# A change to a kernel

A Trainium2 kernel in raw Bass. Each change is traced through the code before it is run; then its result is given, and at the end why.

## The inputs

The reference program's inputs, by name, type and shape:

~~~text
x: float32 [8192, 128]
adj: float32 [8192, 8192]
L0_gnn_gcn_w: float32 [128, 128]
L0_gnn_gcn_b: float32 [128]
L0_gnn_ln_g: float32 [128]
L0_gnn_ln_b: float32 [128]
L0_gnn_w_in: float32 [128, 512]
L0_gnn_conv_w: float32 [256, 4]
L0_gnn_conv_b: float32 [256]
L0_gnn_w_xp: float32 [256, 40]
L0_gnn_w_dt: float32 [8, 256]
L0_gnn_b_dt: float32 [256]
L0_gnn_A_log: float32 [256, 16]
L0_gnn_D_skip: float32 [256]
L0_gnn_w_out: float32 [256, 128]
L0_ffn_W_ih: float32 [512, 128]
L0_ffn_W_hh: float32 [512, 128]
L0_ffn_b_ih: float32 [512]
L0_ffn_b_hh: float32 [512]
L0_ffn_W_lin: float32 [2, 128]
L0_ffn_b_lin: float32 [2]
L0_ffn_fw_att: float32 [1, 128]
L0_ffn_bw_att: float32 [1, 128]
~~~

## The kernel

This version passes the check below. Parts that the changes do not touch are left out, as marked.

~~~python
from contextlib import ExitStack
import numpy as np
import concourse.bass as bass
from concourse import mybir
N = 8192
D = 128
P = 128
CH = 512
NC = N // CH
BLK = N // P
PB = 4
PIECES = BLK // PB
RING = 4
XG = 16
GB = BLK // XG
DIRECT = NC - 3
DI = 256
HV = DI // P
DS = 16
TAPS = 4
HALO = TAPS - 1
DR = 8
BC = 2 * DS
XPW = 3 * BC + DR
SEG = 32
WARM = 32
NSEG = N // SEG
SPC = CH // SEG
HS = NSEG // 2
BG = 2
EPS = 1e-5
TOL = 2.0 ** -21
LN_EXP = "natural_log_exp_and_others"
PARTS = 3
WSIZE = dict(gcn=D, w_in=2 * DI, w_xp=HV * XPW, w_dt=DI, w_out=HV * D, w_ih=4 * D, w_hh=4 * D)
# ... lines 36 to 39 left out
WTOT = _o
VSIZE = dict(gcn_b=1, ln_g=1, ln_b=1, conv_b=HV, conv_w=HV * TAPS, b_dt=HV, d_skip=HV, fw=1, bw=1,
# ... lines 42 to 46 left out
VTOT = _o
SHARED = [("gcn", 0.5, "pre"), ("cen", 1, "pre"), ("var", 2, "pre"), ("xc0", 4, "pre"), ("xc1", 4.5, "pre"),
          ("z0", 5.5, "pre"), ("z1", 6.5, "pre"), ("dbc", 9, "pre"), ("dt0", 10, "pre"), ("dt1", 10.5, "pre"),
          ("out", 11.5, "post"), ("pcen", 12.5, "post"), ("pvar", 13.5, "post")]
LATE = 4
O_SHARED = 9
POOL_HC = (1, 3, 8, 10)
POOL_OUT = (11, 12, 13, 14, 15)
DVE_OUT = tuple(i for i in range(NC) if i not in POOL_OUT)
OUT_BEFORE_CHECK = 6
OUT_ORDER = (0, 1, 11, 2, 3, 12, 4, 5, 13, 6, 7, 14, 8, 9, 15, 10)
C_LOAD = {0: 1, 2: 3, 6: 8, 8: 10}
PRE_STEPS = sum(s[2] == "pre" for s in SHARED)
POST_STEPS = sum(s[2] == "post" for s in SHARED)
def shared_index(step, k, pre, post):
    if isinstance(k, int):
        before = PRE_STEPS * (min(k, NC + 1) - 1) + POST_STEPS * max(0, k - 3)
    else:
        before = (PRE_STEPS + POST_STEPS) * k - (PRE_STEPS + 3 * POST_STEPS)
    names = [s[0] for s in SHARED if (pre and s[2] == "pre") or (post and s[2] == "post")]
    return before + names.index(step)
def drains(k):
    return isinstance(k, int) and k >= NC
def pvar_late(k):
    return 3 <= k < NC
def planned(k, s, stage):
    late = dict(pre=8, post=12)[stage]
    if not drains(k) or s < late:
        return s
    return None if s == late else s - 1
def wait(eng, sem, value):
    if not (isinstance(value, int) and value <= 0):
        eng.wait_ge(sem, value)
def hc_count(cs, n, on_pool):
    per = len(POOL_HC) if on_pool else DS - len(POOL_HC)
    if isinstance(cs, int) and cs >= NC - 2:
        assert on_pool
        return per * (NC - 2) + DS * (cs - (NC - 2)) + n + 1
    return per * cs + sum((m in POOL_HC) == on_pool for m in range(n + 1))
def late_row(cs, n):
    return DS * (cs - (NC - 2)) + n
def build(nc, adj_t, x_rows, x_t, weights, vectors, lstm_bias, out_t):
    F32, BF, I32 = mybir.dt.float32, mybir.dt.bfloat16, mybir.dt.int32
    ALU, ACT, AX = mybir.AluOpType, mybir.ActivationFunctionType, mybir.AxisListType
    x1_dram = nc.dram_tensor("x1_scratch", (NC, P, CH), F32, kind="Internal").ap()
    c_dram = nc.dram_tensor("c_scratch", (NC, DS, CH), F32, kind="Internal").ap()
    xl_dram = nc.dram_tensor("xl_scratch", (NC, P, CH), F32, kind="Internal").ap()
    ctx = ExitStack()
    with ctx:
        def sb(name, shape, dt=F32):
            return ctx.enter_context(nc.sbuf_tensor(name, shape, dt))
        def sem(name):
            return ctx.enter_context(nc.semaphore(name))
# ... lines 100 to 111 left out
        less_one = sb("less_one", [P, 1])
# ... lines 113 to 121 left out
        WORK = 29 * 1024 + 128
        work = sb("work", [P, WORK])
        at = [0]
        def carve(n):
            a = at[0]
            at[0] += n
            assert at[0] <= WORK, at[0]
            return work[:, a:a + n]
        def halves(ap):
            return ap.rearrange("p (h t) -> p h t", h=HV)
# ... lines 132 to 150 left out
        wa, wb, wc, wd = (halves(carve(W2)) for _ in range(4))
# ... lines 152 to 155 left out
        def by_token(ap):
            return ap.rearrange("p h (s t) -> p h s t", s=SPC)
        def by_step(ap):
            return ap.rearrange("p h (t s) -> p h s t", s=SPC)
        sq_rows = work[:, 0:GB * D].rearrange("p (b d) -> p b d", d=D)
        stat = work[:, 4096:4096 + 4 * BLK].rearrange("p (k b) -> p k b", k=4)
        at[0] = 0
# ... lines 163 to 165 left out
        at[0] = late_only
# ... lines 167 to 190 left out
        at[0] = pre_only
        o_in = [carve(N // BG).rearrange("p (c t) -> p c t", c=NC // BG) for _ in range(BG)]
        def last_sum(i, k):
            return (final[:, i, :].rearrange("p (t s) -> p t s", s=SPC),
                    k[:, i * SPC:(i + 1) * SPC].unsqueeze(1).broadcast_to([P, SEG, SPC]))
        def by_chunk_seg(ap):
            return ap.rearrange("p (c s) -> p c s", s=SPC)
        def W(name, lo=0, hi=None):
            o = WOFF[name]
            return w_sb[:, o + lo:o + (WSIZE[name] if hi is None else hi)]
        def V(name, i=0):
            return v_sb[:, VOFF[name] + i:VOFF[name] + i + 1]
        bank = [ctx.enter_context(nc.psum_tensor(f"bank{i}", [P, CH], F32)) for i in range(8)]
# ... lines 204 to 210 left out
        def shared_bank(name, k, pre, post):
            turn = shared_index(name, k, pre, post) - shared_index("gcn", k, True, True) if k == NC else 0
            return (shared, c_bank[0])[turn % 2]
# ... lines 214 to 220 left out
        def sems(names):
            return [sem(n) for n in names.split()]
# ... lines 223 to 237 left out
        cen_ready, pool_hc_done = sems("cen_ready pool_hc_done")
        halo_ready, tap_ready, tap_done, u_ready, sz_ready = sems("halo_ready tap_ready tap_done u_ready sz_ready")
        high_ready, r1_ready, mid_rounded, mid_ready, low_ready = sems("high_ready r1_ready mid_rounded mid_ready low_ready")
        pos_dt, exp_dt, one_dt, log_dt = sems("pos_dt exp_dt one_dt log_dt")
        less_dt = sem("less_dt")
        rem_dt, sum_dt, dt_ready, dtu_ready = sems("rem_dt sum_dt dt_ready dtu_ready")
        b_ready, c_ready, da_ready, dbu_done = sems("b_ready c_ready da_ready dbu_done")
        scan_done, state_saved, hc_done, y_added = sems("scan_done state_saved hc_done y_added")
# ... lines 246 to 259 left out
        def iterations(step):
            def flags(k):
                return k < NC, 1 <= k <= NC, 2 <= k <= NC + 1, 3 <= k <= NC + 2
            for k in range(NC + 3):
                step(k, k % 2, *flags(k))
        def wait_hc(eng, cs, n):
            if n < 0:
                cs, n = cs - 1, n + DS
            if isinstance(cs, int) and cs < 0:
                return
            if n in POOL_HC or (isinstance(cs, int) and cs >= NC - 2):
                eng.wait_ge(pool_hc_done, hc_count(cs, n, True))
            else:
                eng.wait_ge(hc_done, hc_count(cs, n, False))
        def make_xl(eng, ops, k):
            eng.wait_ge(prstd_ready, k - 2)
            if isinstance(k, int) and k - 3 >= DIRECT:
                dest = xls[:, k - 3, :]
                eng.wait_ge(adj_used, PIECES * NC)
            else:
                dest = xlc
                wait(eng, xl_stored, 16 * (k - 3))
            ops.tensor_tensor(out=dest, in0=xd, in1=prs, op=ALU.mult).then_inc(xl_ready, 1)
            if isinstance(k, int) and k - 3 >= DIRECT:
                eng.wait_ge(xl_ready, k - 2)
                ops.memset(xls[0:1, k - 3, :], 1.0).then_inc(xl_last if k == NC + 2 else xl_one, 1)
        @block.sync
        def _(sp):
            def load_x(g):
                cols = slice(g * GB * D, (g + 1) * GB * D)
                sp.dma_start(xh[:, cols], x_rows[:, cols]).then_inc(x_in[g], 16)
            load_x(0)
            def load_rows():
                sp.wait_ge(ones_stored, 16)
                sp.wait_ge(xl_stored, 16 * DIRECT)
                sp.dma_start(xls[:, 0:DIRECT, :], xl_dram[0:DIRECT].rearrange("c p t -> p c t")).then_inc(xls_in, 16)
            def step(k, par, adj, pre, scan, post):
                if k == 2:
                    sp.wait_ge(consts_ready, 1)
# ... lines 299 to 303 left out
                if scan and drains(k):
# ... lines 305 to 309 left out
                    for n in range(DS if k == NC else DS - 1):
# ... lines 311 to 314 left out
                        if i >= LATE:
                            sp.wait_ge(pool_hc_done, len(POOL_HC) * (NC - 2) + i - LATE + 1)
                        sp.dma_start(c_late[i % LATE], c_dram[k - 2, n:n + 1, :].broadcast_to([P, CH])).then_inc(c_late_in[i % LATE], 16)
                if adj:
# ... lines 319 to 357 left out
        def _(pe):
            def fold_bias():
                pe.wait_ge(fold_ready, 6)
                pe.wait_ge(bias_loaded, 16)
                nc.tensor.matmul(shared[:, :], less_first[:, :], W("w_ih"), start=True, stop=False)
                nc.tensor.matmul(shared[:, :], first_row[:, :], bias_rows, start=False, stop=True).then_inc(folded, 1)
                pe.wait_ge(w_ih_ready, 1)
            def step(k, par, adj, pre, scan, post):
                if isinstance(k, int) and k == 1:
                    pe.wait_ge(consts_in, 32)
# ... lines 368 to 371 left out
                def shared_step(name, k=k, pre=pre, post=post):
                    i = shared_index(name, k, pre, post)
                    wait(pe, shared_read, i - 1 if k == NC and name in ("xc1", "z0", "z1", "dbc", "dt1", "out") else i)
                    if k == NC and name == "cen":
                        pe.wait_ge(hc_done, hc_count(NC - 3, DS - 1, False))
                    place = shared_bank(name, k, pre, post)
                    out = place[:, :]
# ... lines 379 to 414 left out
                def spread(bank_, ready, row, n, rows=bc_parts[par]):
                    nc.tensor.matmul(bank_[n % 2][:, :], sel[:, row * P:(row + 1) * P],
                                     rows[:, :], start=True, stop=True).then_inc(ready, 1)
                def spread_c(n):
                    if drains(k):
                        pe.wait_ge(hc_done, hc_count(NC - 3, DS - 1, False))
                    elif n in POOL_HC:
                        return
                    elif n >= 2:
                        wait(pe, hc_done, hc_count(cs, n - 2, False))
                    elif not (isinstance(cs, int) and cs == 0):
                        pe.wait_ge(hc_done, hc_count(cs - 1, DS + n - 2, False))
                    spread(c_bank, c_ready, DS + n, 0 if drains(k) else n)
                def spread_b(s):
# ... lines 429 to 440 left out
                def mid_slot(s):
                    shared_steps(s, 0.5)
                    if not drains(k):
                        spread_b(s)
# ... lines 445 to 457 left out
                def o_input(c):
# ... lines 459 to 462 left out
                    else:
# ... lines 464 to 467 left out
                        if c >= O_SHARED + 3:
                            pe.wait_ge(o_saved, c - 2)
                    nc.tensor.matmul(o_bank[c][:, :], W("w_ih", 3 * D, 4 * D), xls[:, c, :], start=True, stop=True).then_inc(o_made, 1)
                def shared_steps(s, part, stages=("pre",) if k == NC else ("pre", "post")):
                    for name, slot, stage in SHARED:
                        if stage not in stages:
                            continue
                        now = planned(k, s, stage)
                        if now is not None and slot == now + part and (pre if stage == "pre" else post):
                            if name != "pvar" or not pvar_late(k):
                                shared_step(name)
# ... lines 479 to 537 left out
            def inputs(t, b):
                return xls[:, b * (NC // 2):(b + 1) * (NC // 2), bass.ds(t * SPC, SPC)]
            def input_part(t, tau_par, b, alone=False):
                for q in range(3):
                    last = nc.tensor.matmul(cell_gates[b][tau_par][:, q * HS:(q + 1) * HS], W("w_ih", q * D, (q + 1) * D),
                                            inputs(t, b), start=(q == 0), stop=alone and q == 2, skip_group_check=True)
                if alone:
                    last.then_inc(gates_ready, 1)
            def o_alone(t, b):
                nc.tensor.matmul(out_gate[b][:, 0:HS], W("w_ih", 3 * D, 4 * D), inputs(t, b), start=True,
                                 stop=True).then_inc(out_gate_ready, 1)
            def out_part(t, b, placed):
                pe.wait_ge(o_placed, placed)
                nc.tensor.matmul(out_gate[b][:, 0:HS], W("w_hh", 3 * D, 4 * D), hs[:, t, b * HS:(b + 1) * HS],
                                 start=False, stop=True, skip_group_check=True).then_inc(out_gate_ready, 1)
            def o_late(c):
                if c < NC - 1:
                    pe.wait_ge(xl_one, c - DIRECT + 1)
                pe.wait_ge(o_saved, c - 1)
                nc.tensor.matmul(o_bank[c][:, :], W("w_ih", 3 * D, 4 * D), xls[:, c, :], start=True, stop=True).then_inc(o_made, 1)
            def hidden_part(t, tau_par, b, done, first=False):
                if not first:
                    pe.wait_ge(hid_ready, done)
                for q in range(3):
                    last = nc.tensor.matmul(cell_gates[b][tau_par][:, q * HS:(q + 1) * HS], W("w_hh", q * D, (q + 1) * D),
                                            hs[:, t, b * HS:(b + 1) * HS],
                                            start=False, stop=(q == 2), skip_group_check=True)
                last.then_inc(gates_ready, 1)
                out_part(t, b, done)
            def logits(u, q, earlier):
                pe.wait_ge(wsel_ready, earlier + u + 1)
                nc.tensor.matmul(l_bank[q][:, 0:NSEG], wlin, hs[:, u + 1, :], start=True, stop=True).then_inc(logit_ready, 1)
            def two_steps(t, done, first, last_pair, from_zero=False, earlier=None):
                for e in range(2):
                    for b in range(2):
                        if not (from_zero and e == 0):
                            hidden_part(t + e, e, b, done + 2 * (t + e) + (b - 1), first and e == 0)
                        if earlier is not None and b == 1 and not (first and e == 0):
                            logits(t + (e - 1), 1 - e, earlier)
                        if not (last_pair and e == 1):
                            input_part(t + e + 1, 1 - e, b)
            def run_steps(begin, done, from_zero=False, earlier=None):
                two_steps(begin, done, True, False, from_zero, earlier)
                with pe.Fori(begin + 2, SEG - 3, 2) as t:
                    two_steps(t, done, False, False, False, earlier)
                two_steps(SEG - 2, done, False, True, False, earlier)
            pe.wait_ge(o_saved, O_SHARED + 3)
            for b in range(2):
                if b == 0:
                    input_part(SEG - WARM, 0, b, True)
                    o_alone(SEG - WARM, b)
                    o_late(NC - 2)
                else:
                    pe.wait_ge(xl_one, NC - DIRECT - 1)
                    pe.wait_ge(xl_last, 1)
                    input_part(SEG - WARM, 0, b, True)
                    o_alone(SEG - WARM, b)
                    o_late(NC - 1)
            run_steps(SEG - WARM, -2 * (SEG - WARM), from_zero=True)
            for b in range(2):
                input_part(0, 0, b)
            with pe.While(lambda: pe.snap(go_on)):
# ... lines 600 to 604 left out
                pe.wait_ge(agree_ready, pn + 1)
                nc.tensor.matmul(count_ps, ones_w[:, :], agree, start=True, stop=True).then_inc(agree_sum, 1)
                for b in range(2):
                    input_part(0, 0, b)
# ... lines 609 to 613 left out
        def _(act):
# ... lines 615 to 617 left out
            for g in range(XG):
# ... lines 619 to 623 left out
                act.wait_ge(row_var, g + 1)
                nc.scalar.activation(stat[:, 2, blk], stat[:, 1, blk], ACT.Ln,
                                     bias=eps[:, :], scale=1.0 / D).then_inc(row_ln, 1)
                act.wait_ge(row_ln, g + 1)
                nc.scalar.activation(stat[:, 3, blk], stat[:, 2, blk], ACT.Exp,
# ... lines 629 to 632 left out
            def step(k, par, adj, pre, scan, post):
                cs, q = k - 2, 1 - par
                def written(name):
                    act.wait_ge(shared_written, shared_index(name, k, pre, post) + 1)
                def from_bank(name):
                    return shared_bank(name, k, pre, post)
                def pre_part(s):
                    if s == 0:
                        written("gcn")
                        nc.scalar.activation(ht, from_bank("gcn")[:, :], ACT.Relu, bias=V("gcn_b")).then_inc(shared_read, 1)
                    if s == 1:
                        written("cen")
                        nc.scalar.activation(sq, from_bank("cen")[:, :], ACT.Square).then_inc(squared, 1)
                        nc.scalar.activation(ht, from_bank("cen")[:, :], ACT.Copy).then_inc(shared_read, 1)
                    if s == 2:
                        written("var")
                        wait(act, xl_ready, k - 3)
                        nc.scalar.activation(rs, from_bank("var")[:, :], ACT.Ln, bias=eps[:, :]).then_inc(ln_ready, 1)
                        act.wait_ge(ln_ready, k)
                        nc.scalar.activation(from_bank("var")[:, :], rs, ACT.Exp, scale=-0.5).then_inc(rstd_ready, 1)
                    if s == 3:
                        act.wait_ge(shared_read, shared_index("var", k, pre, post) + 1)
                        nc.scalar.activation(ht, ht, ACT.Identity, bias=V("ln_b"), scale=V("ln_g")).then_inc(h_ready, 1)
                    def tap(i, dest):
                        for h in range(HV):
                            if i == 0:
                                last = nc.scalar.activation(dest[:, h, :], xc[q][:, h, i:i + CH], ACT.Identity,
                                                            bias=V("conv_b", h), scale=V("conv_w", h * TAPS + i))
                            else:
                                last = nc.scalar.activation(dest[:, h, :], xc[q][:, h, i:i + CH], ACT.Copy,
                                                            scale=V("conv_w", h * TAPS + i))
                        last.then_inc(tap_ready, 1)
                    if s == 4:
                        for h in range(HV):
                            written(f"xc{h}")
                            nc.scalar.activation(xc[q][:, h, HALO:HALO + CH], from_bank(f"xc{h}")[:, :], ACT.Copy).then_inc(shared_read, 1)
                        act.wait_ge(shared_read, shared_index("xc1", k, pre, post) + 1)
                        act.wait_ge(halo_ready, k)
                        tap(0, wd)
                    if s == 5:
                        tap(1, wa)
                        nc.scalar.activation(xc[1 - q][:, :, 0:HALO], xc[q][:, :, CH:CH + HALO], ACT.Copy).then_inc(halo_ready, 1)
                    if s in (6, 7):
                        h = s - 6
                        if post and h == 0:
                            act.wait_ge(y_ready, k - 2)
                        written(f"z{h}")
                        nc.scalar.activation(sz[q][:, h, :], from_bank(f"z{h}")[:, :], ACT.Copy).then_inc(shared_read, 1)
                    if s == 6:
                        tap(2, wb)
                        tap(3, wc)
                    if s == 8:
                        act.wait_ge(tap_done, HALO * k)
                        nc.scalar.activation(u[q], wd, ACT.Silu).then_inc(u_ready, 1)
                        act.wait_ge(shared_read, shared_index("z1", k, pre, post) + 1)
                        nc.scalar.activation(sz[q], sz[q], ACT.Silu).then_inc(sz_ready, 1)
                        act.preload_act_table_set(LN_EXP)
                    if s == 9:
                        written("dbc")
                        wait(act, c_stored, 16 * (k - 1))
                        nc.scalar.activation(dbc[0:XPW, :], from_bank("dbc")[0:XPW, :], ACT.Copy).then_inc(shared_read, 1)
                        act.wait_ge(shared_read, shared_index("dbc", k, pre, post) + 1)
                        act.dma_start(c_dram[k - 1], dbc[DS:2 * DS, :]).then_inc(c_stored, 16)
                        nc.scalar.activation(bc_parts[q][:, :], dbc[0:PARTS * BC, :], ACT.Copy).then_inc(high_ready, 1)
                    if s == 10:
                        for h in range(HV):
                            written(f"dt{h}")
                            nc.scalar.activation(wa[:, h, :], from_bank(f"dt{h}")[:, :], ACT.Relu, bias=V("b_dt", h)).then_inc(pos_dt, 1)
                            nc.scalar.activation(wb[:, h, :], from_bank(f"dt{h}")[:, :], ACT.Abs, bias=V("b_dt", h)).then_inc(shared_read, 1)
                    if s == 11:
                        act.wait_ge(shared_read, shared_index("dt1", k, pre, post) + 1)
                        nc.scalar.activation(wb, wb, ACT.Exp, scale=-1.0).then_inc(exp_dt, 1)
                        act.wait_ge(exp_dt, k)
                        nc.scalar.activation(wc, wb, ACT.Identity, bias=1.0).then_inc(one_dt, 1)
                        act.wait_ge(one_dt, k)
                        nc.scalar.activation(wd, wc, ACT.Ln).then_inc(log_dt, 1)
                        act.wait_ge(log_dt, k)
                        nc.scalar.activation(wc, wc, ACT.Identity, bias=less_one[:, :]).then_inc(less_dt, 1)
                    if s == 12:
                        act.wait_ge(r1_ready, k)
                        nc.scalar.activation(bc_mid[:, :], r1[0:PARTS * BC, :], ACT.Copy).then_inc(mid_rounded, 1)
                        act.wait_ge(mid_rounded, k)
                        nc.scalar.activation(bc_parts[q][BC:2 * BC, :], bc_mid[BC:2 * BC, :], ACT.Copy).then_inc(mid_ready, 1)
                def post_part(s):
                    if s == 0:
                        for h in range(HV):
                            last = nc.scalar.activation(yv[:, h, :], u[q][:, h, :], ACT.Copy, scale=V("d_skip", h))
                        last.then_inc(skip_ready, 1)
                    if s == 13:
                        act.wait_ge(shared_read, shared_index("out", k, pre, post) + 1)
                        act.dma_start(x1_dram[k - 3], x1c).then_inc(x1_stored, 16)
                        wait(act, xl_ready, k - 3)
                        written("pcen")
                        nc.scalar.activation(psq, from_bank("pcen")[:, :], ACT.Square).then_inc(psq_ready, 1)
                        nc.scalar.activation(xd, from_bank("pcen")[:, :], ACT.Copy).then_inc(shared_read, 1)
                    if s == 14 and not pvar_late(k):
                        post_deviation(k, pre, post)
                def post_deviation(k, pre, post, parts=(0, 1)):
                    i = shared_index("pvar", k, pre, post)
                    if 0 in parts:
                        act.wait_ge(shared_written, i + 1)
                        nc.scalar.activation(prs, shared_bank("pvar", k, pre, post)[:, :], ACT.Ln, bias=eps[:, :]).then_inc(shared_read, 1)
                    if 1 in parts:
                        act.wait_ge(shared_read, i + 1)
                        nc.scalar.activation(prs, prs, ACT.Exp, scale=-0.5).then_inc(prstd_ready, 1)
                def save_o(c):
                    act.wait_ge(o_made, c + 1)
                    if c == 0:
                        act.wait_ge(dtu_ready, NC)
                        act.wait_ge(c_stored, 16 * NC)
                    nc.scalar.activation(o_in[c // (NC // BG)][:, c % (NC // BG), :], o_bank[c][:, :], ACT.Copy).then_inc(o_saved, 1)
                def load_c(n):
                    i = POOL_HC.index(n)
                    b = (len(POOL_HC) * par + i) % 2
                    act.wait_ge(c_stored, 16 * (cs + 1))
                    wait(act, pool_hc_done, hc_count(cs, n, True) - 2)
                    act.dma_start(c_rows[b], c_dram[cs, n:n + 1, :].broadcast_to([P, CH])).then_inc(c_row_in[b], 16)
                def save_state(c, n):
                    act.wait_ge(scan_done, HV * DS * c + HV * (n + 1))
                    nc.scalar.activation(hstate[:, HV * n:HV * n + HV], hb[n % 2][:, :, CH - 1],
                                         ACT.Copy).then_inc(state_saved, 1)
                for s in range(16):
                    if pre and s == 0:
# ... lines 756 to 760 left out
                    if s == 0 and pvar_late(k - 1):
                        post_deviation(k - 1, True, True, (0,))
                    if scan:
                        if s == 0:
                            act.wait_ge(dt_ready, cs + 1)
                        for h in range(HV):
                            wait(act, scan_done, HV * DS * cs + (HV * (s - 1) + h + 1))
                            nc.scalar.activation(da[h], dt[par][:, h, :], ACT.Exp,
                                                 scale=a_neg[:, h * DS + s:h * DS + s + 1]).then_inc(da_ready, 1)
                        if s > 0:
                            save_state(cs, s - 1)
                        elif not (isinstance(k, int) and k == 2):
                            save_state(cs - 1, DS - 1)
                    if k == NC + 1 and 3 <= s < 3 + O_SHARED:
                        save_o(s - 3)
                    if s == 0 and pvar_late(k - 1):
                        post_deviation(k - 1, True, True, (1,))
                    if scan and not drains(k) and s in C_LOAD:
                        load_c(C_LOAD[s])
                    if pre:
                        pre_part(planned(k, s, "pre"))
                    if post:
                        post_part(planned(k, s, "post"))
                    if k == NC + 2 and s == 1:
                        for c in range(O_SHARED, O_SHARED + 3):
# ... lines 786 to 795 left out
            def save_o_late(c):
                act.wait_ge(o_made, c + 1)
                nc.scalar.activation(o_in[1][:, c - NC // BG, :], o_bank[c][:, :], ACT.Copy).then_inc(o_saved, 1)
            def place_o(t, b):
                nc.scalar.activation(out_gate[b][:, 0:HS], o_in[b][:, :, bass.ds(t * SPC, SPC)], ACT.Copy).then_inc(o_placed, 1)
            def cell_step(t, e, done, following, opening=False):
                for b in range(2):
# ... lines 803 to 808 left out
                    if opening:
                        if b == 1:
                            save_o_late(NC - 2)
                            save_o_late(NC - 1)
                        act.wait_ge(o_saved, NC // BG if b == 0 else NC)
                    act.wait_ge(o_read, done + b + 1)
                    place_o(following, b)
                    act.wait_ge(cell_ready, done + b + 1)
                    nc.scalar.activation(tc[b], c_st[:, b * HS:(b + 1) * HS], ACT.Tanh).then_inc(tc_ready, 1)
            def double(u, q, earlier):
                act.wait_ge(a_ready, earlier + u + 1)
                nc.scalar.activation(h2[q], hs[:, u + 1, :], ACT.Copy, scale=2.0).then_inc(h2_ready, 1)
            assert WARM == SEG
            cell_step(0, 0, 0, 1, True)
            cell_step(1, 1, 2, 2)
            with act.Fori(2, SEG - 3, 2) as t:
# ... lines 825 to 828 left out
            with act.While(lambda: act.snap(go_on)):
# ... lines 830 to 847 left out
                act.wait_ge(total_ready, pn + 1)
                nc.scalar.activation(k_bank, inc[:, 0:NSEG], ACT.Identity, bias=bw_total, scale=fwbw).then_inc(k_placed, 1)
                nc.scalar.activation(k_seg, inc[:, 0:NSEG], ACT.Identity, bias=bw_total, scale=fwbw).then_inc(k_ready, 1)
                act.wait_ge(flag_ready, pn + 1)
                act.sem_inc(flag_seen, 1)
                act.reg_load(go_on, flag[0:1, 0:1])
                act.reg_add(pass_no, pass_no, 1)
        @block.gpsimd
        def _(pool):
            nc.gpsimd.memset(cen_w[:, :], -1.0 / D).then_inc(cen_ready, 1)
            pool.wait_ge(cen_ready, 1)
            nc.gpsimd.affine_select(out=cen_w[:, :], in_=cen_w[:, :], compare_op=ALU.not_equal, fill=1.0 - 1.0 / D, base=0,
                                    pattern=[[-1, P]], channel_multiplier=1).then_inc(cen_ready, 1)
            nc.gpsimd.memset(first_row[:, :], 0.0).then_inc(fold_ready, 1)
            nc.gpsimd.memset(less_first[:, :], 0.0).then_inc(fold_ready, 1)
            pool.wait_ge(fold_ready, 2)
            nc.gpsimd.memset(first_row[:, 0:1], 1.0).then_inc(fold_ready, 1)
            nc.gpsimd.affine_select(out=less_first[:, :], in_=less_first[:, :], compare_op=ALU.not_equal, fill=1.0, base=0,
                                    pattern=[[-1, P]], channel_multiplier=1).then_inc(fold_ready, 1)
            pool.wait_ge(fold_ready, 4)
            nc.gpsimd.memset(less_first[0:1, :], -1.0).then_inc(fold_ready, 1)
            pool.wait_ge(fold_ready, 5)
            nc.gpsimd.memset(less_first[:, 0:1], 0.0).then_inc(fold_ready, 1)
            pool.wait_ge(xn_ready, XG)
            nc.gpsimd.memset(sel[:, :], 0.0).then_inc(sel_ready, 1)
            view = sel[:, :].rearrange("p (n m) -> p n m", m=P)
            for g in range(PARTS):
                pool.wait_ge(sel_ready, g + 1)
                nc.gpsimd.affine_select(out=view, in_=view, compare_op=ALU.not_equal, fill=1.0, base=-BC * g,
                                        pattern=[[-1, BC], [0, P]], channel_multiplier=1).then_inc(sel_ready, 1)
            pool.wait_ge(consts_in, 32)
            def step(k, par, adj, pre, scan, post):
                cs, q = k - 2, 1 - par
                def add_tap(s):
                    i = s - 4
                    pool.wait_ge(tap_ready, TAPS * (k - 1) + (i + 1))
                    if i > 1:
                        pool.wait_ge(tap_done, HALO * (k - 1) + (i - 1))
                    nc.gpsimd.tensor_tensor(out=wd, in0=wd, in1=(wa, wb, wc)[i - 1], op=ALU.add).then_inc(tap_done, 1)
                def pre_part(s):
                    if s == 10:
                        pool.wait_ge(high_ready, k)
                        nc.gpsimd.tensor_tensor(out=r1[0:PARTS * BC, :], in0=dbc[0:PARTS * BC, :], in1=bc_parts[q][:, :],
                                                op=ALU.subtract).then_inc(r1_ready, 1)
                    if s == 12:
                        pool.wait_ge(less_dt, k)
                        nc.gpsimd.tensor_tensor(out=wb, in0=wc, in1=wb, op=ALU.subtract).then_inc(rem_dt, 1)
                        pool.wait_ge(pos_dt, HV * k)
                        pool.wait_ge(rem_dt, k)
                        nc.gpsimd.tensor_tensor(out=wa, in0=wa, in1=wb, op=ALU.subtract).then_inc(sum_dt, 1)
                    if s == 13:
                        pool.wait_ge(mid_rounded, k)
                        if drains(k):
                            pool.wait_ge(pool_hc_done, hc_count(cs, 13, True))
                        elif scan:
                            pool.wait_ge(y_added, (DS - 1) * cs + 11)
                        else:
                            pool.wait_ge(sum_dt, k)
                        nc.gpsimd.tensor_tensor(out=bc_parts[q][2 * BC:3 * BC, :], in0=r1[2 * BC:3 * BC, :],
                                                in1=bc_mid[2 * BC:3 * BC, :], op=ALU.subtract).then_inc(low_ready, 1)
                        pool.wait_ge(low_ready, k)
                        pool.wait_ge(sum_dt, k)
                        pool.wait_ge(log_dt, k)
                        nc.gpsimd.tensor_tensor(out=dt[q], in0=wa, in1=wd, op=ALU.add).then_inc(dt_ready, 1)
                def make_dtu():
                    pool.wait_ge(dt_ready, k)
                    nc.gpsimd.tensor_tensor(out=dtu[q], in0=dt[q], in1=u[q], op=ALU.mult).then_inc(dtu_ready, 1)
                def post_part(s):
                    if s == 0 and not drains(k):
                        pool.wait_ge(y_added, (DS - 1) * (k - 2))
                        pool.wait_ge(skip_ready, k - 2)
                        nc.gpsimd.tensor_tensor(out=yv, in0=yv, in1=acc, op=ALU.add).then_inc(y_skip, 1)
                        if pvar_late(k - 1):
                            make_xl(pool, nc.gpsimd, k - 1)
                        gate_y()
                def gate_y():
                    pool.wait_ge(y_skip, k - 2)
                    pool.wait_ge(sz_ready, k - 2)
                    nc.gpsimd.tensor_tensor(out=by_step(yp), in0=by_token(yv), in1=by_token(sz[q]), op=ALU.mult).then_inc(y_ready, 1)
                def add(n):
                    wait_hc(pool, cs, n)
                    if n == 1:
                        wait_hc(pool, cs, 0)
                    if n > 1:
                        pool.wait_ge(y_added, (DS - 1) * cs + (n - 1))
                    nc.gpsimd.tensor_tensor(out=acc, in0=hc[0] if n == 1 else acc, in1=hc[n % 2],
                                            op=ALU.add).then_inc(y_added, 1)
                def make_hc(n):
                    if drains(k):
                        i = late_row(cs, n)
                        pool.wait_ge(c_late_in[i % LATE], 16 * (i // LATE) + 16)
                        c = c_late[i % LATE]
                    else:
                        i = POOL_HC.index(n)
                        b = (len(POOL_HC) * par + i) % 2
                        pool.wait_ge(c_row_in[b], 8 * (len(POOL_HC) * cs + (i - b)) + 16)
                        c = c_rows[b]
                    pool.wait_ge(scan_done, HV * DS * cs + HV * (n + 1))
                    if drains(k):
                        if n < 2:
                            pool.wait_ge(y_added, (DS - 1) * (NC - 2))
                        wait(pool, y_summed, DS * (cs - (NC - 2)) + (n - 1))
                    elif n >= 2:
                        pool.wait_ge(y_added, (DS - 1) * cs + max(n - 2, 1))
                    else:
                        wait(pool, y_added, (DS - 1) * cs + (n - 1))
                    nc.gpsimd.tensor_tensor(out=hc[n % 2], in0=hb[n % 2], in1=c.unsqueeze(1).broadcast_to([P, HV, CH]),
                                            op=ALU.mult).then_inc(pool_hc_done, 1)
                if drains(k) and k == NC:
                    pool.wait_ge(adj_used, PIECES * NC)
                    nc.gpsimd.memset(ident, 0.0).then_inc(ident_ready, 1)
                    pool.wait_ge(ident_ready, 1)
                    nc.gpsimd.affine_select(out=ident, in_=ident, compare_op=ALU.not_equal, fill=1.0, base=0,
                                            pattern=[[-1, P]], channel_multiplier=1).then_inc(ident_ready, 1)
                if drains(k) and pvar_late(k - 1):
                    make_xl(pool, nc.gpsimd, k - 1)
                for s in range(16):
                    if post and s == 0:
                        post_part(s)
                    if scan and not drains(k) and s >= 1 and s - 1 in POOL_HC:
                        make_hc(s - 1)
                    if pre and s in (5, 6, 7):
                        add_tap(s)
                    if pre:
                        pre_part(planned(k, s, "pre"))
                    if post and drains(k) and k < NC + 2 and s == (2 if k == NC else 3):
                        gate_y()
                    if pre and drains(k) and planned(k, s, "pre") == 13:
                        make_dtu()
                    if scan and drains(k):
                        if not (k == NC + 1 and s == DS - 1):
                            make_hc(s)
                    elif scan and s >= 2:
                        add(s - 1)
                    if pre and not drains(k) and s == 13:
                        make_dtu()
                    if post and s > 0:
                        post_part(planned(k, s, "post"))
                if scan and not drains(k):
                    add(DS - 1)
                if post and drains(k) and k < NC + 2:
                    make_xl(pool, nc.gpsimd, k)
            iterations(step)
            pass_no = pool.alloc_register("pool_pass")
            go_on = pool.alloc_register("pool_go")
            pool.reg_mov(pass_no, 0)
            pool.reg_mov(go_on, 1)
            pool.sem_inc(a_ready, 2)
            pool.wait_ge(x1_in, 16)
            with pool.While(lambda: pool.snap(go_on)):
                pn = pool.snap(pass_no)
                with pool.Fori(0, SEG - 1, 2) as t:
                    for e in range(2):
                        cols = bass.ds((t + e) * SPC, SPC)
                        pool.wait_ge(h2_ready, SEG * pn + (t + e + 1))
                        pool.wait_ge(out_done, 16 * NC * pn + 16)
                        nc.gpsimd.tensor_tensor(out=final[:, :, cols], in0=by_chunk_seg(h2[e]), in1=x1_all[:, :, cols],
                                                op=ALU.add).then_inc(a_ready, 1)
                pool.wait_ge(k_ready, pn + 1)
                pool.wait_ge(fin_ready, SEG * pn + SEG)
                for i in POOL_OUT:
                    o, add = last_sum(i, k_seg)
                    nc.gpsimd.tensor_tensor(out=o, in0=o, in1=add, op=ALU.add).then_inc(out_pool, 1)
                pool.wait_ge(flag_ready, pn + 1)
                pool.sem_inc(flag_seen, 1)
                pool.reg_load(go_on, flag[0:1, 0:1])
                pool.reg_add(pass_no, pass_no, 1)
        @block.vector
        def _(dve):
            nc.vector.memset(mean_w[:, :], 1.0 / D)
            nc.vector.memset(eps[:, :], EPS)
            nc.vector.memset(less_one[:, :], -1.0)
            nc.vector.memset(hstate[:, :], 0.0)
            nc.vector.memset(xc[0][:, :, 0:HALO], 0.0).then_inc(halo_ready, 1)
            nc.vector.memset(ones_w[:, :], 1.0).then_inc(consts_ready, 1)
            def blocks(g):
                return slice(GB * g, GB * g + GB)
            def spread(k, g):
                return stat[:, k, blocks(g)].unsqueeze(2).broadcast_to([P, GB, D])
            def centre(g):
                dve.wait_ge(x_in[g], 16)
                nc.vector.reduce_sum(stat[:, 0, blocks(g)], xn[:, blocks(g), :], axis=AX.X).then_inc(row_sum, 1)
                dve.wait_ge(row_sum, g + 1)
                nc.vector.tensor_scalar(stat[:, 0, blocks(g)], stat[:, 0, blocks(g)], 1.0 / D, None, ALU.mult).then_inc(row_mean, 1)
                dve.wait_ge(row_mean, g + 1)
                nc.vector.tensor_tensor(out=xn[:, blocks(g), :], in0=xn[:, blocks(g), :], in1=spread(0, g),
                                        op=ALU.subtract).then_inc(row_centred, 1)
            centre(0)
            for g in range(XG):
# ... lines 1037 to 1048 left out
            def link(ins):
                n[0] += 1
                ins.then_inc(check_step, 1)
                dve.wait_ge(check_step, n[0])
            def step(k, par, adj, pre, scan, post):
                cs, q = k - 2, 1 - par
                def written(name):
                    dve.wait_ge(shared_written, shared_index(name, k, pre, post) + 1)
                def side_part(slot):
                    s, t = planned(k, slot, "pre"), planned(k, slot, "post")
                    if drains(k):
                        if post and slot == (1 if k == NC else 2):
                            finish_y()
                    if post and t == 12:
                        written("out")
                        dve.wait_ge(xt_in[q], 8 * (k - 3 - q) + 16)
                        wait(dve, x1_stored, 16 * (k - 3))
                        nc.vector.tensor_tensor(out=x1c, in0=xt[q], in1=shared_bank("out", k, pre, post)[:, :], op=ALU.add).then_inc(shared_read, 1)
                    if pre and s == 3:
                        dve.wait_ge(rstd_ready, k)
                        nc.vector.tensor_tensor(out=ht, in0=ht, in1=shared_bank("var", k, pre, post)[:, :], op=ALU.mult).then_inc(shared_read, 1)
                def finish_y():
                    dve.wait_ge(skip_ready, k - 2)
                    if k == NC:
                        dve.wait_ge(y_added, (DS - 1) * (NC - 2))
                        nc.vector.tensor_tensor(out=yv, in0=yv, in1=acc, op=ALU.add).then_inc(y_skip, 1)
                    else:
                        dve.wait_ge(y_summed, DS * (k - NC))
                        for h in range(HV):
                            last = nc.vector.tensor_tensor(out=yv[:, h, :], in0=yv[:, h, :], in1=y_bank[h][:, :], op=ALU.add)
                            if k == NC + 2:
                                last.then_inc(y_half_sum, 1)
# ... lines 1081 to 1086 left out
                def both(ap):
                    return ap[:, :].unsqueeze(1).broadcast_to([P, HV, CH])
                def make_dbu(n):
                    dve.wait_ge(b_ready, DS * cs + n + 1)
                    wait(dve, scan_done, HV * (DS * cs + n - 1) if isinstance(cs, int) else HV * DS * cs + HV * (n - 1))
                    nc.vector.tensor_tensor(out=dbu[n % 2], in0=dtu[par], in1=both(b_bank[n % 2]),
                                            op=ALU.mult).then_inc(dbu_done, 1)
                def make_hc(n):
                    dve.wait_ge(c_ready, hc_count(cs, n, False))
                    dve.wait_ge(scan_done, HV * DS * cs + HV * (n + 1))
                    wait(dve, y_added, (DS - 1) * cs + (max(n - 2, 1) if n >= 2 else n - 1))
                    nc.vector.tensor_tensor(out=hc[n % 2], in0=hb[n % 2], in1=both(c_bank[n % 2]),
                                            op=ALU.mult).then_inc(hc_done, 1)
                def make_last_hc():
                    n = DS - 1
                    dve.wait_ge(c_ready, hc_count(NC - 3, n, False) + 1)
                    dve.wait_ge(scan_done, HV * DS * cs + HV * (n + 1))
                    dve.wait_ge(y_summed, DS * (cs - (NC - 2)) + (n - 1))
                    nc.vector.tensor_tensor(out=hc[n % 2], in0=hb[n % 2], in1=both(c_bank[0]), op=ALU.mult).then_inc(last_hc, 1)
                def after_scan(n):
                    if not drains(k) and n not in POOL_HC:
                        make_hc(n)
                    if k == NC + 1 and n == DS - 1:
                        make_last_hc()
                def lstm_setup():
# ... lines 1112 to 1124 left out
                    nc.vector.tensor_tensor(out=wlin, in0=V("w_lin", 1).broadcast_to([P, P]),
                                            in1=V("w_lin", 0).broadcast_to([P, P]), op=ALU.subtract).then_inc(lstm_init, 1)
                for s in range(16):
                    side_part(s)
# ... lines 1129 to 1137 left out
                    for h in range(HV):
# ... lines 1139 to 1143 left out
                        nc.vector.tensor_tensor_scan(hb[s % 2][:, h, :], da[h], dbu[s % 2][:, h, :],
                                                     hstate[:, HV * s + h:HV * s + h + 1],
                                                     ALU.mult, ALU.add).then_inc(scan_done, 1)
                    if s >= 1:
                        after_scan(s - 1)
# ... lines 1149 to 1158 left out
            def cell_step(t, e, done, between=None):
                for b in range(2):
# ... lines 1161 to 1166 left out
                    nc.vector.tensor_tensor(out=c_st[:, seg], in0=ig_fc[b][:, 0:HS], in1=ig_fc[b][:, HS:2 * HS],
                                            op=ALU.add).then_inc(cell_ready, 1)
                    if between is not None:
                        between[2 * b]()
# ... lines 1171 to 1181 left out
            with dve.While(lambda: dve.snap(go_on)):
# ... lines 1183 to 1185 left out
                def select(u, q):
                    dve.wait_ge(logit_ready, done + u + 1)
                    nc.vector.scalar_tensor_tensor(out=wsel[q], in0=l_bank[q][:, 0:NSEG], scalar=tie, in1=hs[:, u + 1, :],
                                                   op0=ALU.is_gt, op1=ALU.mult).then_inc(wsel_ready, 1)
                def accumulate(u, q):
                    dve.wait_ge(wsel_ready, done + u + 3)
                    nc.vector.tensor_tensor(out=cum[q], in0=cum[1 - q], in1=wsel[q], op=ALU.add).then_inc(cum_ready, 1)
                def own_term(u, q):
                    cols = bass.ds(u * SPC, SPC)
                    dve.wait_ge(a_ready, done + u + 3)
                    nc.vector.scalar_tensor_tensor(out=final[:, :, cols], in0=by_chunk_seg(wsel[q]), scalar=negfw,
                                                   in1=final[:, :, cols], op0=ALU.mult, op1=ALU.add).then_inc(e_ready, 1)
                def sum_term(u, q):
                    cols = bass.ds(u * SPC, SPC)
                    dve.wait_ge(e_ready, done + u + 1)
                    dve.wait_ge(cum_ready, SEG * pn + pn + u + 2)
                    nc.vector.scalar_tensor_tensor(out=final[:, :, cols], in0=by_chunk_seg(cum[q]), scalar=fwbw,
                                                   in1=final[:, :, cols], op0=ALU.mult, op1=ALU.add).then_inc(fin_ready, 1)
                def side(u, q):
                    return [lambda: select(u, q), lambda: accumulate(u, q), lambda: own_term(u, q), lambda: sum_term(u, q)]
                base = checks * pn + links_before
                k = [0]
                def then(ins):
                    k[0] += 1
                    ins.then_inc(check_step, 1)
                    dve.wait_ge(check_step, base + k[0])
                E = NSEG - 1
# ... lines 1213 to 1229 left out
                accumulate(SEG - 2, 0)
                nc.vector.tensor_tensor(out=diff[:, E:2 * E], in0=c_st[:, 0:E], in1=c_in[:, 1:NSEG], op=ALU.subtract).then_inc(diff_ready, 1)
                select(SEG - 1, 1)
                dve.wait_ge(cum_ready, SEG * pn + pn + SEG)
                accumulate(SEG - 1, 1)
                own_term(SEG - 2, 0)
                nc.vector.tensor_tensor(out=diff[:, 0:E], in0=hs[:, SEG, 0:E], in1=hs[:, 0, 1:NSEG], op=ALU.subtract).then_inc(diff_ready, 1)
                dve.wait_ge(cum_ready, SEG * pn + pn + (SEG + 1))
                nc.vector.tensor_tensor_scan(inc[:, 1:1 + NSEG], cum[1], cum[1], inc[:, 0:1], ALU.add,
# ... lines 1239 to 1246 left out
                for i in DVE_OUT:
                    o, add = last_sum(i, k_bank)
                    nc.vector.tensor_tensor(out=o, in0=o, in1=add, op=ALU.add).then_inc(out_ready, 1)
                    if i == OUT_BEFORE_CHECK:
                        dve.wait_ge(diff_squared, 2 * pn + 2)
# ... lines 1252 to 1263 left out
_INS = ["adj_t", "x_rows", "x_t", "weights", "vectors", "lstm_bias"]
def kernel(**inputs):
# ... lines 1266 to 1270 left out
    def by_half(v):
        v = v.reshape(HV, P, -1)
        return np.concatenate([v[h] for h in range(HV)], axis=1)
# ... lines 1274 to 1279 left out
    def col(v):
        return v.reshape(P, 1)
# ... lines 1282 to 1294 left out
    args = [nc.dram_tensor(n, arrays[n].shape, mybir.dt.from_np(arrays[n].dtype), kind="ExternalInput").ap() for n in _INS]
    out = nc.dram_tensor("out_t", (NC, P, CH), mybir.dt.float32, kind="ExternalOutput").ap()
# ... lines 1297 to 1301 left out
~~~

## The check

Each version is built for the chip and then run in the instruction-level simulator with its race detector on. The run must end, and the outputs must be finite and agree with the reference within bounds. A version can fail by a data race, a semaphore race, a deadlock, NaN or inf, wrong values, a read of memory that it has not written, or a refusal by the build. The simulator fills memory that was never written with NaN and refuses most reads of bytes that still belong to an earlier tile. The race detector takes semaphore waits and drains, with what follows from them, as order. Queue order serves between TensorE's matmuls and transposes, except in the row-tile case below; on another engine it does not order a compute instruction's write after an earlier compute instruction's read, whatever the distance. It also counts as data races, when nothing orders them, two engines on one PSUM bank and 32-partition quadrant, reads included; two matmuls from different row tiles of one tiling mode into one bank and quadrant; and two Pool instructions in which different Q7 cores both read or both write the same 16 partitions, the cores being counted from each operand's start partition. A wait on an engine's compute instruction covers its earlier compute instructions. Most reads of SBUF or PSUM bytes last written under another tensor's name are refused, padding included.

## Change 1, to the kernel above

~~~diff
--- before.py
+++ after.py
@@ -705,9 +705,9 @@
                         act.wait_ge(exp_dt, k)
                         nc.scalar.activation(wc, wb, ACT.Identity, bias=1.0).then_inc(one_dt, 1)
                         act.wait_ge(one_dt, k)
-                        nc.scalar.activation(wd, wc, ACT.Ln).then_inc(log_dt, 1)
-                        act.wait_ge(log_dt, k)
-                        nc.scalar.activation(wc, wc, ACT.Identity, bias=less_one[:, :]).then_inc(less_dt, 1)
+                        nc.scalar.activation(wd, wc, ACT.Identity, bias=less_one[:, :]).then_inc(less_dt, 1)
+                        act.wait_ge(less_dt, k)
+                        nc.scalar.activation(wc, wc, ACT.Ln).then_inc(log_dt, 1)
                     if s == 12:
                         act.wait_ge(r1_ready, k)
                         nc.scalar.activation(bc_mid[:, :], r1[0:PARTS * BC, :], ACT.Copy).then_inc(mid_rounded, 1)
@@ -890,25 +890,24 @@
                         nc.gpsimd.tensor_tensor(out=r1[0:PARTS * BC, :], in0=dbc[0:PARTS * BC, :], in1=bc_parts[q][:, :],
                                                 op=ALU.subtract).then_inc(r1_ready, 1)
                     if s == 12:
-                        pool.wait_ge(less_dt, k)
-                        nc.gpsimd.tensor_tensor(out=wb, in0=wc, in1=wb, op=ALU.subtract).then_inc(rem_dt, 1)
                         pool.wait_ge(pos_dt, HV * k)
-                        pool.wait_ge(rem_dt, k)
-                        nc.gpsimd.tensor_tensor(out=wa, in0=wa, in1=wb, op=ALU.subtract).then_inc(sum_dt, 1)
+                        pool.wait_ge(exp_dt, k)
+                        nc.gpsimd.tensor_tensor(out=wa, in0=wa, in1=wb, op=ALU.add).then_inc(sum_dt, 1)
+                        if not scan:
+                            take_rem()
                     if s == 13:
                         pool.wait_ge(mid_rounded, k)
-                        if drains(k):
-                            pool.wait_ge(pool_hc_done, hc_count(cs, 13, True))
-                        elif scan:
-                            pool.wait_ge(y_added, (DS - 1) * cs + 11)
-                        else:
-                            pool.wait_ge(sum_dt, k)
+                        pool.wait_ge(rem_dt, k)
                         nc.gpsimd.tensor_tensor(out=bc_parts[q][2 * BC:3 * BC, :], in0=r1[2 * BC:3 * BC, :],
                                                 in1=bc_mid[2 * BC:3 * BC, :], op=ALU.subtract).then_inc(low_ready, 1)
                         pool.wait_ge(low_ready, k)
-                        pool.wait_ge(sum_dt, k)
+                        pool.wait_ge(rem_dt, k)
                         pool.wait_ge(log_dt, k)
-                        nc.gpsimd.tensor_tensor(out=dt[q], in0=wa, in1=wd, op=ALU.add).then_inc(dt_ready, 1)
+                        nc.gpsimd.tensor_tensor(out=dt[q], in0=wa, in1=wc, op=ALU.add).then_inc(dt_ready, 1)
+                def take_rem():
+                    pool.wait_ge(less_dt, k)
+                    pool.wait_ge(sum_dt, k)
+                    nc.gpsimd.tensor_tensor(out=wa, in0=wa, in1=wd, op=ALU.subtract).then_inc(rem_dt, 1)
                 def make_dtu():
                     pool.wait_ge(dt_ready, k)
                     nc.gpsimd.tensor_tensor(out=dtu[q], in0=dt[q], in1=u[q], op=ALU.mult).then_inc(dtu_ready, 1)
@@ -977,8 +976,12 @@
                     if scan and drains(k):
                         if not (k == NC + 1 and s == DS - 1):
                             make_hc(s)
+                        if pre and planned(k, s, "pre") == 12:
+                            take_rem()
                     elif scan and s >= 2:
                         add(s - 1)
+                        if pre and s == 12:
+                            take_rem()
                     if pre and not drains(k) and s == 13:
                         make_dtu()
                     if post and s > 0:
~~~

### Trace

1. The diff in order.
 - ACT, `s == 11`: `wd` now receives `wc` with `bias=less_one` and increments `less_dt`; after a wait on `less_dt`, `Ln` runs in place on `wc` and increments `log_dt`. Touched: `wc`, `wd`, `less_dt`, `log_dt`.
 - Pool, `s == 12`: the subtraction into `wb` is gone; `wa = wa + wb` increments `sum_dt` after waits on `pos_dt` and `exp_dt`; `take_rem()` follows if not `scan`.
 - Pool, `s == 13`: three alternative waits (`pool_hc_done`, `y_added`, `sum_dt`) become `rem_dt >= k`; the later `sum_dt` wait becomes `rem_dt`; `dt[q]` adds `wc` instead of `wd`.
 - New `take_rem`: waits `less_dt`, `sum_dt`; `wa = wa - wd`; increments `rem_dt`.
 - Pool slot loop: two call sites for `take_rem`, in the draining branch at planned 12 and in the `elif scan` branch at `s == 12`.

2. Arithmetic. The old value was relu - ((w - 1) - e) + ln w, with e = exp(-|x|) and w the rounded 1 + e. The new one is ((relu + e) - (w - 1)) + ln w. These agree algebraically. With relu = 0 the sum is e, and e - (w - 1) is the same small remainder with opposite sign, so nothing changes. With relu > 0 there is one additional fp32 rounding, about half an ulp of relu + e. That is of the order of 1e-7 relative. The check's bounds are not printed, and `select` contains a hard `is_gt`; a flip there would need a near tie.

3. ACT `s == 11`. Does writing `wd` collide with an earlier reader? `nc.scalar.activation(u[q], wd, ACT.Silu)` at `s == 8` read it on ACT, and queue order alone does not protect a write after a read. The line before the new write is `act.wait_ge(one_dt, k)`; that increment comes from an ACT instruction later than the Silu, so the wait covers it. Pool's tap writes of `wd` were covered at `s == 8` by `act.wait_ge(tap_done, HALO * k)`.

4. In-place `Ln` on `wc`. The previous reader of `wc` is the new `Identity` into `wd`, and `act.wait_ge(less_dt, k)` stands between them. The writer of `wc` is covered by `one_dt`. Pool's earlier read of `wc` (third tap) is under `tap_done`. Does `Identity` before `Ln` read a wrong table? The Trainium skill's ScalarE page says cheap functions are in every set, and `preload_act_table_set(LN_EXP)` at `s == 8` selects the set with exp and ln. Closed.

5. Pool sum at planned 12. `pool.wait_ge(pos_dt, HV * k)`: two increments per k, so both halves of `wa` are written (k = 1 needs 2, k = 16 needs 32). `pool.wait_ge(exp_dt, k)`: one per k, incremented by the Exp that finally writes `wb`. ACT reads `wb` for `one_dt` at the same time as Pool reads it; two reads of SBUF by two engines are not a conflict under the check. `wa` was last read on Pool by the first tap, and ACT's Relu overwrote it after `tap_done`. Operands are full [P, HV, CH] in SBUF, as Pool requires.

6. Where does `take_rem` run? It must run exactly once per k from 1 to 16.
 - k = 1: `scan` false, so it runs inside `pre_part(12)`. Neither loop branch runs, since both need `scan`. One call.
 - k = 2 and k = 9: `scan` true, not draining; at `s = 12`, `add(11)` then `take_rem()`. One call. `pre_part(12)` precedes it in the same slot, so `sum_dt` reaches k first.
 - k = 16: draining. `planned(16, 13, "pre")` = 12, so at `s = 13` `pre_part(12)`, `make_hc(13)`, `take_rem()`. One call.
 - k = 17, 18: `pre` is false. No call.
 So `rem_dt` equals k after trip k. The name `take_rem` is defined in `step` before the slot loop calls `pre_part`, so the closure resolves.

7. The removed waits before the `low_ready` subtraction. That instruction works on partitions 64 to 95 with operands starting at 64, so its Q7 cores differ from those of full-width Pool instructions. The Trainium skill's GPSIMD page states that consecutive Pool instructions are not a barrier between cores. Question: is every earlier Pool instruction covered by `rem_dt >= k`?
 - k = 1: `take_rem` is the last Pool instruction of `s = 12`; `s = 13` opens with `pre_part(13)`. Covered.
 - k = 9: after `take_rem` at `s = 12`, `post_part` acts only at `s == 0`; at `s = 13`, `make_hc` needs 12 in `POOL_HC` = (1, 3, 8, 10), which is false; `add(12)` comes after `pre_part(13)`. So `take_rem` is the immediate predecessor, and its completion covers `add(11)`.
 - k = 16: `make_hc(13)` then `take_rem` at `s = 13`; `pre_part(13)` at `s = 14` is next, since `gate_y` is at `s == 2`. Covered, `make_hc(13)` included.
 Had `take_rem` stayed before `add(11)` or `make_hc(13)`, the wait would have missed them; the placement after them is what closes this.

8. After that subtraction, `pool.wait_ge(low_ready, k)` still precedes the full-width `dt` add. The write into `bc_parts[q]` rows 64 to 95 against Pool's own `r1` read of those rows: that read is earlier on Pool and covered by `rem_dt`. Against PE reads of an older scan: the Pool stream still passes through `add(11)` or `make_hc(13)` and their waits before it, and ACT wrote the same rows earlier under `high_ready`, so ordering is no weaker than through the removed waits.

9. `dt[q] = wa + wc`. `wa` is final at `rem_dt`, waited twice; `wc` holds the logarithm at `log_dt >= k`, also waited. `take_rem` reads `wd` under `less_dt >= k`, incremented by the instruction that writes `wd`. Its `wa` update follows `sum_dt`.

10. Next trip's overwrites. ACT writes `wd`, `wa`, `wb`, `wc` by taps at slots 4 to 6 of k + 1. Is Pool's now later read of `wc` finished? At `s == 0`, ACT does `act.wait_ge(dt_ready, cs + 1)`; for k + 1 = 2 that is 1, for 16 it is 15. It covers the `dt` add and everything earlier on Pool. After k = 16, the `o_in` region is entered behind `act.wait_ge(dtu_ready, NC)`, which is later still. Left-out setup of the other late carves cannot be checked.

11. Deadlock. ACT's slot 11 chain waits only on ACT semaphores and bank turns. Besides `rem_dt`, which `take_rem` increments ahead of the waits on it, Pool's added waits name `exp_dt`, `less_dt`, `sum_dt`, all incremented by instructions not dependent on that trip's `rem_dt`. At k = 16, `take_rem` sits behind `make_hc(13)`, whereas the old code's low subtraction also waited for that instruction. No cycle appears.

12. Weighing. No printed line leaves a race or a stale read. The riskiest place is the partition-64 subtraction, closed by `pool.wait_ge(rem_dt, k)` with `take_rem` as the immediate predecessor in all three phases. The residue is the extra rounding and unseen lines. The forecast is a pass.

Verdict before the run: it passes the check (chance of passing: 88 in 100).

### Result

The version passed the check.

## Why change 1 passed

A near version failed with a data race:

~~~text
RaceCondition: Serialization hazard (Pool instruction with Q7 core 4 reading SBUF partitions 64-79 then Pool instruction with Q7 core 0 reading SBUF partitions 64-79): the earlier instruction is Pool instruction #47 and engine Pool is only synchronized with Pool instructions through #46 when the current instruction issues; two Q7 cores both reading, or both writing, the same 16 SBUF partitions at the same time can corrupt data and hang the Pool engine (seen on trn2 hardware). Make the Pool engine wait for the earlier instruction's completion before it issues the current one.
Earlier instruction:
[cut]
~~~

From that version to this one:

~~~diff
--- before.py
+++ after.py
@@ -898,10 +898,5 @@
                     if s == 13:
                         pool.wait_ge(mid_rounded, k)
-                        if drains(k):
-                            pool.wait_ge(pool_hc_done, hc_count(cs, 13, True))
-                        elif scan:
-                            pool.wait_ge(y_added, (DS - 1) * cs + 11)
-                        else:
-                            pool.wait_ge(rem_dt, k)
+                        pool.wait_ge(rem_dt, k)
                         nc.gpsimd.tensor_tensor(out=bc_parts[q][2 * BC:3 * BC, :], in0=r1[2 * BC:3 * BC, :],
                                                 in1=bc_mid[2 * BC:3 * BC, :], op=ALU.subtract).then_inc(low_ready, 1)
~~~

The low-part subtraction is the place most easily broken. It reads `r1[2 * BC:3 * BC, :]`, and `BC` = 32 puts its operands at partition 64. The check supplies the rule that decides the case, and the message shows it at work: the Q7 cores are counted from the operand's start partition, so core 0 serves 64-79 here. Core 4 serves those partitions in a full-width instruction. The GPSIMD page agrees that consecutive Pool instructions are no barrier between cores.

The subtraction must therefore wait for the Pool instruction just before it. With a scan that is `take_rem()`, issued after `add(11)` or `make_hc(13)`. The line `pool.wait_ge(rem_dt, k)` waits for exactly that one and covers the earlier ones.

The near version kept `y_added, (DS - 1) * cs + 11` and `hc_count(cs, 13, True)`. These stop one instruction short, at `add(11)` and `make_hc(13)`. The message fits: synchronized through #46, with #47 still open. The pair is not named, but the repair changes only the waits of the scanning trips, and `take_rem()` is the one instruction that the kept waits miss, so #47 is `take_rem()` in a scanning trip. The near version's no-scan branch already waited on `rem_dt`. The kernel before the change had no `take_rem()` there, so `add(11)` or `make_hc(13)` was the last full-width instruction and the old waits sufficed.

The trace in hindsight. Step 7 decided it: it named `take_rem` as the immediate predecessor at k = 1, 9 and 16, and the near version's failure shows that a wait ending one Pool instruction earlier misses it. Step 6's one call per k recounts correctly, with `planned(16, 13, "pre")` = 12. Step 10's `dt_ready` values, 1 and 15, are also right. The pass settles, for the simulator, step 2's doubt about the extra rounding and step 10's about left-out late carves; that doubt rested on unseen lines. Behaviour on a chip is not run.

To carry over. When a full-width Pool instruction is moved or added ahead of one whose operands start at another partition, check that the wait before the latter names the last Pool instruction now issued before it, in every phase of the loop.
